# A change to a kernel

A Trainium2 kernel in Tile. Each change is traced through the code before it is run; then its result is given, and at the end why.

## The reference

~~~python
import numpy as np
import jax
import jax.numpy as jnp
def _softmax(x, axis=-1):
    return jax.nn.softmax(x, axis=axis)
def _gelu(x):
    return jax.nn.gelu(x, approximate=True)
def _silu(x):
    return jax.nn.silu(x)
def _sigmoid(x):
    return jax.nn.sigmoid(x)
def _layernorm(x, axis=-1, eps=1e-5):
    m = jnp.mean(x, axis=axis, keepdims=True)
    v = jnp.var(x, axis=axis, keepdims=True)
    return (x - m) / jnp.sqrt(v + eps)
def _scatter_add(tgt, idx, src, axis=0):
    return tgt.at[idx].add(src)
def _segment_sum(src, seg, n):
    return jax.ops.segment_sum(src, seg, n)
kernel_name = 'mk_conv_preact_d2_conv_nchw8_5b6c1f'
def setup_inputs(seed: int = 0):
    np.random.seed(seed)
    _w = jnp.asarray
    def _rec_inputs():
        import jax
        import jax.numpy as jnp
        _gk = jax.random.key(seed)
        x = 0.4999 + 0.2886 * jax.random.normal(jax.random.fold_in(_gk, 1), (32, 8, 256, 256), jnp.float32)
        return x
    x = _rec_inputs()
    def _L0_conv_setup():
        import jax, jax.numpy as jnp
        import numpy as np
        B, C_IN, C_OUT, HID, H, W = (32, 8, 8, 128, 256, 256)
        R, EPS, BETA, STEPS = (3.9, 0.3, 0.15, 15)
        GATE_HID = 8
        def _conv(x, w, b=None, groups=1):
            kh, kw = (w.shape[-2], w.shape[-1])
            y = jax.lax.conv_general_dilated(x, w, window_strides=(1, 1), padding=[(kh // 2, kh // 2), (kw // 2, kw // 2)], dimension_numbers=('NCHW', 'OIHW', 'NCHW'), feature_group_count=groups)
            if b is not None:
                y = y + b[None, :, None, None]
            return y
        key = jax.random.key(seed)
        ks = jax.random.split(key, 10)
        x = jax.random.uniform(ks[0], (B, C_IN, H, W), dtype=jnp.float32)
        K_raw = jnp.abs(jax.random.uniform(ks[1], (C_OUT, 1, 3, 3), dtype=jnp.float32))
        K_local = K_raw / K_raw.sum(axis=(-1, -2), keepdims=True)
        s = 0.05
        Wp = jax.random.normal(ks[2], (HID, C_IN, 3, 3), dtype=jnp.float32) * s
        bp = jax.random.normal(ks[3], (HID,), dtype=jnp.float32) * s
        Wu = jax.random.normal(ks[4], (C_OUT, HID, 1, 1), dtype=jnp.float32) * s
        bu = jax.random.normal(ks[5], (C_OUT,), dtype=jnp.float32) * s
        gate_in = C_IN + 2 * C_OUT
        Wg1 = jax.random.normal(ks[6], (GATE_HID, gate_in, 3, 3), dtype=jnp.float32) * s
        bg1 = jax.random.normal(ks[7], (GATE_HID,), dtype=jnp.float32) * s
        Wg2 = jax.random.normal(ks[8], (C_OUT, GATE_HID, 1, 1), dtype=jnp.float32) * s
        bg2 = jax.random.normal(ks[9], (C_OUT,), dtype=jnp.float32) * s
        return dict(x=x, K_local=K_local, Wp=Wp, bp=bp, Wu=Wu, bu=bu, Wg1=Wg1, bg1=bg1, Wg2=Wg2, bg2=bg2)
    _L0_conv_all = _L0_conv_setup()
    _L0_conv_in = {k: v for k, v in _L0_conv_all.items() if k in ('K_local', 'Wp', 'bp', 'Wu', 'bu', 'Wg1', 'bg1', 'Wg2', 'bg2', )}
    del _L0_conv_all
    def _L1_conv_setup():
        import jax
        import jax.numpy as jnp
        from jax import lax
        import numpy as np
        MAX_Q = 127.0
        def _quantize(v, scale):
            return jnp.clip(jnp.round(v * scale), -MAX_Q, MAX_Q)
        key = jax.random.key(seed)
        kx, kw, kb = jax.random.split(key, 3)
        x = jax.random.normal(kx, (32, 8, 384, 384), dtype=jnp.float32)
        weight = jax.random.normal(kw, (8, 8, 3, 3), dtype=jnp.float32) * 0.1
        bias = jax.random.normal(kb, (8,), dtype=jnp.float32) * 0.01
        return {'x': x, 'weight': weight, 'bias': bias}
    _L1_conv_all = _L1_conv_setup()
    _L1_conv_in = {k: v for k, v in _L1_conv_all.items() if k in ('weight', 'bias', )}
    del _L1_conv_all
    return {
        "x": x,
        "L0_conv_K_local": _L0_conv_in["K_local"],
        "L0_conv_Wp": _L0_conv_in["Wp"],
        "L0_conv_bp": _L0_conv_in["bp"],
        "L0_conv_Wu": _L0_conv_in["Wu"],
        "L0_conv_bu": _L0_conv_in["bu"],
        "L0_conv_Wg1": _L0_conv_in["Wg1"],
        "L0_conv_bg1": _L0_conv_in["bg1"],
        "L0_conv_Wg2": _L0_conv_in["Wg2"],
        "L0_conv_bg2": _L0_conv_in["bg2"],
        "L1_conv_weight": _L1_conv_in["weight"],
        "L1_conv_bias": _L1_conv_in["bias"],
    }
def reference(x, L0_conv_K_local, L0_conv_Wp, L0_conv_bp, L0_conv_Wu, L0_conv_bu, L0_conv_Wg1, L0_conv_bg1, L0_conv_Wg2, L0_conv_bg2, L1_conv_weight, L1_conv_bias):
    import jax
    import jax.numpy as jnp
    def _L0_conv_ref(x, K_local, Wp, bp, Wu, bu, Wg1, bg1, Wg2, bg2):
        import jax, jax.numpy as jnp
        import numpy as np
        B, C_IN, C_OUT, HID, H, W = (32, 8, 8, 128, 256, 256)
        R, EPS, BETA, STEPS = (3.9, 0.3, 0.15, 15)
        GATE_HID = 8
        def _conv(x, w, b=None, groups=1):
            kh, kw = (w.shape[-2], w.shape[-1])
            y = jax.lax.conv_general_dilated(x, w, window_strides=(1, 1), padding=[(kh // 2, kh // 2), (kw // 2, kw // 2)], dimension_numbers=('NCHW', 'OIHW', 'NCHW'), feature_group_count=groups)
            if b is not None:
                y = y + b[None, :, None, None]
            return y
        drive = x[:, :C_OUT]
        grid = drive
        for _ in range(STEPS):
            mapped = R * grid * (1.0 - grid)
            local = _conv(mapped, K_local, groups=C_OUT)
            physics = (1.0 - EPS) * mapped + EPS * local
            grid = (1.0 - BETA) * physics + BETA * drive
        cml_out = jnp.clip(grid, 0.0001, 1.0 - 0.0001)
        h = jax.nn.relu(_conv(x, Wp, bp))
        nca_out = jax.nn.sigmoid(_conv(h, Wu, bu))
        gin = jnp.concatenate([x, cml_out, nca_out], axis=1)
        g = jax.nn.sigmoid(_conv(jax.nn.relu(_conv(gin, Wg1, bg1)), Wg2, bg2))
        return g * cml_out + (1.0 - g) * nca_out
    def _L1_conv_ref(x, weight, bias):
        import jax
        import jax.numpy as jnp
        from jax import lax
        import numpy as np
        MAX_Q = 127.0
        def _quantize(v, scale):
            return jnp.clip(jnp.round(v * scale), -MAX_Q, MAX_Q)
        sx = MAX_Q / jnp.max(jnp.abs(x))
        sw = MAX_Q / jnp.max(jnp.abs(weight))
        qx = _quantize(x, sx)
        qw = _quantize(weight, sw)
        out_i32 = lax.conv_general_dilated(qx, qw, window_strides=(1, 1), padding=[(1, 1), (1, 1)], lhs_dilation=(1, 1), rhs_dilation=(1, 1), dimension_numbers=('NCHW', 'OIHW', 'NCHW'))
        out = out_i32 / (sx * sw)
        return out + bias[None, :, None, None]
    def _gn(v, G=4, eps=1e-5):
        B_, C_, H_, W_ = v.shape
        g = v.reshape(B_, G, C_ // G, H_, W_)
        m = jnp.mean(g, axis=(2, 3, 4), keepdims=True)
        s = jnp.var(g, axis=(2, 3, 4), keepdims=True)
        return ((g - m) / jnp.sqrt(s + eps)).reshape(v.shape)
    def _ln_c(v, eps=1e-6):
        m = jnp.mean(v, axis=1, keepdims=True)
        s = jnp.var(v, axis=1, keepdims=True)
        return (v - m) / jnp.sqrt(s + eps)
    def _ln_t(v, eps=1e-5):
        m = jnp.mean(v, axis=-1, keepdims=True)
        s = jnp.var(v, axis=-1, keepdims=True)
        return (v - m) / jnp.sqrt(s + eps)
    def _to_tokens(v):
        B_, C_, H_, W_ = v.shape
        return v.reshape(B_, C_, H_ * W_).transpose(0, 2, 1)
    def _from_tokens(t, like):
        B_, C_, H_, W_ = like.shape
        return t.transpose(0, 2, 1).reshape(B_, C_, H_, W_)
    x = x + _L0_conv_ref(_gn(x), L0_conv_K_local, L0_conv_Wp, L0_conv_bp, L0_conv_Wu, L0_conv_bu, L0_conv_Wg1, L0_conv_bg1, L0_conv_Wg2, L0_conv_bg2)
    x = x + _L1_conv_ref(_gn(x), L1_conv_weight, L1_conv_bias)
    return x
~~~

## The kernel

This version passes the check below. Parts that the changes do not touch are left out, as marked.

~~~python
from contextlib import ExitStack
import numpy as np
import concourse.bass as bass
import concourse.tile as tile
from concourse import mybir
from concourse._compat import with_exitstack
F32 = mybir.dt.float32
BF16 = mybir.dt.bfloat16
F32R = mybir.dt.float32r
AF = mybir.ActivationFunctionType
ALU = mybir.AluOpType
AX = mybir.AxisListType
DRAM = bass.MemoryType.DRAM
PSUM = bass.MemoryType.PSUM
P = 128
C = 8
H = W = 256
HID = 128
R_CML, EPS_CML, BETA, STEPS = 3.9, 0.3, 0.15, 15
GN_EPS = 1e-5
MAX_Q = 127.0
ROUND = 1.5 * 2.0**23
NB = 19
STEP = 14
PW = W + 2
PROWS = 268
ROW = 2 * C * PW
PART = PROWS * C * W
R4 = 32
NT = 9
TSTEP = 28
NJ = W // 4
# ... lines 33 to 57 stand in the diff
    for g in range(4):
        k[:, K_GRP + g] = c // 2 == g
    return k
def _patches(kl):
    q, r = np.arange(P) // R4, 2 * (np.arange(P) % 16) + np.arange(P) // 16 % 2
    dq, ky = q[:, None] - q[None, :], r[:, None] - r[None, :] + 1
    upper = (q >= 2)[:, None] & np.ones((P, P), bool)
    kxs = [dq + 2, dq, np.where(upper, dq - 2, dq + 4)]
    out, centre = np.zeros((P, kl.shape[0], 3, P), np.float32), np.zeros((P, 3, P), np.float32)
    for i, kx in enumerate(kxs):
        ok = (kx >= 0) & (kx <= 2) & (ky >= 0) & (ky <= 2)
        for c in range(kl.shape[0]):
            out[:, c, i, :] = np.where(ok, kl[c][ky.clip(0, 2), kx.clip(0, 2)], 0.0)
# ... lines 71 to 73 left out
def kernel_body(
# ... lines 75 to 82 left out
    wg1: bass.AP,
# ... lines 84 to 87 left out
    out: bass.AP,
):
    nc = tc.nc
    B = x.shape[0]
    V, S, G, T = nc.vector, nc.scalar, nc.gpsimd, nc.tensor
    def dram_ap(t, offset, dims):
# ... lines 94 to 101 stand in the diff
    junk = cp.tile([P, 2], F32, name="junk")
# ... lines 103 to 109 stand in the diff
    wp_lo = cp.tile([P, 3, HID], F32R, name="wp_lo")
    wu_z = cp.tile([HID, 56], F32, name="wu_z")
    bp_sb = cp.tile([P, 1], F32, name="bp_sb")
    bv = cp.tile([P, 4], F32, name="bv")
    sw = cp.tile([P, 1], F32, name="sw")
    mean_y = cp.tile([P, B], F32, name="mean_y")
    rstd_y = cp.tile([P, B], F32, name="rstd_y")
    dev_y = cp.tile([P, B], F32, name="dev_y")
    zt = cp.tile([P, 64], F32, name="zt")
    xp_s = [dp.tile([PROWS, 2, C, PW], F32, name=f"xp_s{i}") for i in range(NBUF)]
    gs_s = [dp.tile([3, PROWS, C, W], F32, name=f"gs_s{i}") for i in range(NBUF)]
    y_s = [dp.tile([PROWS, C, W], F32, name=f"y_s{b}") for b in range(B)]
    with tc.tile_pool(name="prep", bufs=1) as pp, tc.tile_pool(name="prep2", bufs=2) as pp2:
        kt = pp.tile([P, K_COLS], F32, name="kt")
        nc.sync.dma_start(kt, konst)
# ... lines 125 to 127 left out
        nc.sync.dma_start(gw, wg1)
# ... lines 129 to 133 left out
        nc.sync.dma_start(wp32, wp)
        V.tensor_copy(wp_hi, wp32)
        V.tensor_tensor(wp_lo, wp32, wp_hi.bitcast(F32), ALU.subtract)
        G.memset(wu_z, 0.0)
        nc.sync.dma_start(wu_z[:, 24:32], wu)
        nc.sync.dma_start(bp_sb, bp)
# ... lines 140 to 164 stand in the diff
        V.tensor_scalar(kc, kc, lin * (1.0 - EPS_CML), None, ALU.mult)
        for c in range(C):
            V.scalar_tensor_tensor(lw[:, c], lw[:, c], lin * EPS_CML, kc, ALU.mult, ALU.add)
        def blocks(dst, src, off):
            for dy in range(3):
                t = kt[:, K_M + dy * P : K_M + (dy + 1) * P].rearrange("p (r o) -> p r o", o=C)
                w = src[:, off(dy) : off(dy) + C].unsqueeze(1).to_broadcast([P, 16, C])
                if dy == 0:
                    V.tensor_tensor(dst.rearrange("p (r o) -> p r o", o=C), t, w, ALU.mult)
                else:
                    tmp = pp2.tile([P, P], F32, name="tmp", tag="tmp")
                    V.tensor_tensor(tmp.rearrange("p (r o) -> p r o", o=C), t, w, ALU.mult)
                    V.tensor_tensor(dst, dst, tmp, ALU.add)
        V.tensor_tensor(
            gw2.rearrange("p (r o) -> p r o", o=C),
            kt[:, K_M + P : K_M + 2 * P].rearrange("p (r o) -> p r o", o=C),
            g2.unsqueeze(1).to_broadcast([P, 16, C]),
            ALU.mult,
        )
        wmax = pp.tile([P, 1], F32, name="wmax")
        V.tensor_reduce(wmax, wl, AX.X, ALU.max, apply_absolute_value=True)
        wall = pp.tile([P, 1], F32, name="wall")
        G.partition_all_reduce(wall, wmax, P, bass.bass_isa.ReduceOp.max)
        V.reciprocal(sw, wall)
        V.tensor_scalar(sw, sw, MAX_Q, None, ALU.mult)
        V.tensor_scalar(wl, wl, sw, None, ALU.mult)
        V.tensor_scalar(wl, wl, ROUND, ROUND, ALU.add, ALU.subtract)
        V.tensor_scalar(wl, wl, MAX_Q, -MAX_Q, ALU.min, ALU.max)
        for dx in range(3):
            t32 = pp2.tile([P, P], F32, name="t32", tag="t32")
            blocks(t32, wl, lambda dy: (dy * 3 + dx) * C)
            V.tensor_copy(qw[:, dx, :], t32)
    with ExitStack() as one:
        one.enter_context(tc.manual_schedule(engines={mybir.EngineType.PE}))
# ... lines 199 to 215 stand in the diff
        d_a = [fixed([P, TU, NJ], f"d_a{i}") for i in range(4)]
        d_b = [fixed([P, TU, NJ + 1], f"d_b{i}") for i in range(4)]
        for t in m_a:
            G.memset(t[:, :, 0], 0.0)
            G.memset(t[:, :, NJ + 1], 0.0)
        for t in d_b:
            G.memset(t[:, :, 0], 0.0)
            G.memset(t[:, :, NJ], 0.0)
        def normalise(jobs):
            def begin(b, gs):
                xrs = []
                for g in gs:
                    xr = xp.tile([P, 2, 2, W], F32, name="xr", tag="xr")
                    nc.sync.dma_start(
                        xr.rearrange("p c h w -> p (c h) w"),
                        dram_ap(x, (b * C + 2 * g) * H * W, [[W, P], [P * W, 4], [1, W]]),
                    )
                    xrs.append(xr)
                return b, gs, xrs
            def take(b, gs, xrs):
                mv = st.tile([P, 2, 2], F32, name="mv", tag="mv")
                stats = st.tile([P, 2, 2, 6], F32, name="stats", tag="stats")
                for i, xr in enumerate(xrs):
                    for j in range(2):
                        V.bn_stats(stats[:, i, j, :], xr[:, j].rearrange("p h w -> p (h w)"))
                    V.bn_aggr(mv[:, i, :], stats[:, i].rearrange("p j s -> p (j s)"))
                return b, gs, xrs, mv
            def scale(b, gs, xrs, mv):
                n = len(gs)
                m = mean_x[:, b, gs[0] : gs[0] + n]
                pm = ps_c.tile([P, 512], F32, name="pm", tag="pt")
                T.matmul(pm[:, 0:n], avg, mv[:, :n, 0], start=True, stop=True)
                V.tensor_copy(m, pm[:, 0:n])
# ... lines 249 to 274 left out
            def end(b, gs, xrs, e):
# ... lines 276 to 278 left out
                rstd = rstd_x[:, b, gs[0] : gs[0] + n]
                V.tensor_scalar(rstd, pv[:, 0:n], GN_EPS, None, ALU.add)
                G.tensor_tensor(rstd, rstd, mhalf[:, 0:n], ALU.pow)
                for g, xr in zip(gs, xrs):
                    flat = xr.rearrange("p c h w -> p (c h w)")
# ... lines 284 to 299 left out
            ahead = None
            for job in [*jobs, None]:
# ... lines 302 to 307 left out
                ahead = take(*now) if job else None
                yield 0.5
        NG = B // GB
        ready = set()
        def lattice(g):
            def load(u):
                c, out, dmas = u % C, [], []
                assert all((u // C * GB + i, c // 2) in ready for i in range(GB))
                for s in range(2):
                    i = (2 * u + s) % 4
                    da, db = d_a[i], d_b[i]
                    for k in range(2):
                        src = gs_s[((u // C) * GB + 2 * s + k) % NBUF]
# ... lines 321 to 342 left out
            def store(b, c, fmt, t, k):
                dmas = []
                for q in range(4):
                    o = 1 if fmt == "b" and q == 0 else 0
                    phase = (q if fmt == "a" else (q + 3) % 4) * NJ
                    for odd in range(2):
                        part = R4 * q + 16 * odd
# ... lines 350 to 386 left out
            for c in range(C):
                u = g * C + c
                ds = units[u]
                for step in range(STEPS):
# ... lines 391 to 395 left out
                    for i, ts in enumerate(tiles):
# ... lines 397 to 402 left out
                        for part in range(3):
                            for s, a2b, n, pt in jobs:
# ... lines 405 to 409 left out
                                T.matmul(
                                    pt[half], lw[:, c, k, half], beside if part == 2 else own,
                                    start=part < 2, stop=part > 0,
                                )
                        for s, a2b, n, pt in jobs:
                            gt = gp.tile([P, 6 * (NJ + 1)], F32, name="gt", tag="gt")
                            gt = gt[:, : 6 * n].rearrange("p (t j) -> p t j", j=n)
                            d = ds[s][1 if a2b else 0]
                            V.scalar_tensor_tensor(gt, pt, FLOOR, d[:, ts, :], ALU.max, ALU.add)
                            if step == STEPS - 1:
                                V.tensor_scalar(d[:, ts, :], gt, 0.0001, 1.0 - 0.0001, ALU.max, ALU.min)
                                continue
                            to = m_b[s][:, ts, :] if a2b else m_a[s][:, ts, 1 : 1 + NJ]
                            V.scalar_tensor_tensor(to, gt, 1.0, gt, ALU.subtract, ALU.mult)
                            if a2b:
                                edge = m_b[s][:, ts, 0 : NJ + 1 : NJ]
                                G.tensor_tensor(
                                    edge, edge, junk.unsqueeze(1).to_broadcast([P, 6, 2]), ALU.mult
                                )
                        for s, a2b, n, pt in jobs:
                            for k in range(2):
                                if i != k + 1:
                                    continue
                                if step == STEPS - 1:
                                    b = g * GB + 2 * s + k
                                    later.extend(store(b, c, "b" if a2b else "a", ds[s][1 if a2b else 0], k))
                                elif not a2b:
                                    exchange(m_a[s], k)
                        if step == STEPS - 1 and u + 1 in units:
                            begin(units[u + 1], ts)
                        background(3)
                    yield 5.91
# ... lines 442 to 484 stand in the diff
                                stop=(dx == 2 and w is wp_lo),
                            )
# ... lines 487 to 509 stand in the diff
                        acc.rearrange("p (k j q) -> p k q j", k=2, q=4),
                        AF.Sigmoid, bias=bv[:, 2:3],
                    )
# ... lines 513 to 568 stand in the diff
            for i, t in enumerate((mean_x, rstd_x)):
                V.tensor_tensor(pick, t[:, b, :], grp, ALU.mult)
                V.tensor_reduce(sc[:, i : i + 1], pick, AX.X, ALU.add)
# ... lines 572 to 603 stand in the diff
        PARTS = (
            (1, slice(0, 256), slice(0, 256)),
            (0, slice(64, 256), slice(0, 192)),
            (0, slice(1, 64), slice(192, 255)),
            (2, slice(0, 192), slice(64, 256)),
# ... lines 609 to 720 stand in the diff
                yield from gen
        def together(main, t_main, filler, t_filler):
            done_m = done_f = 0.0
            for w in main:
                done_m += w
                while filler and done_f * t_main < done_m * t_filler:
# ... lines 727 to 730 left out
            if filler:
                for _ in filler:
                    pass
        def both(a, t_a, b, t_b):
            done_a = done_b = 0.0
            while a or b:
# ... lines 737 to 741 left out
                    done_a += w
                else:
                    w = next(b, None)
                    if w is None:
                        b = None
# ... lines 747 to 753 stand in the diff
                yield from f(b)
        units, later, issued, stored, sums = {}, [], [0], {}, []
        def after(g, gen):
            while issued[0] < stored[g]:
                yield 4.0
            yield from gen
        T_NCA, T_GATE, T_PREP, T_LATTICE = 520.0, 158.0, 34.0, 8 * 45 * 1.97
        for _ in prep(0, ((0,),)):
            pass
        for g in range(NG):
            fill, t = images(nca, g), T_NCA
            if g:
                fill, t = both(fill, t, after(g - 1, images(gate, g - 1)), T_GATE), t + T_GATE
# ... lines 767 to 773 stand in the diff
        for _ in images(gate, NG - 1):
            pass
        while sums:
            sums.pop(0)()
    with ExitStack() as two:
        two.enter_context(tc.manual_schedule())
        pool = lambda name, bufs, **kw: two.enter_context(
            tc.tile_pool(name=name, bufs=bufs, reuse_waits="tile", **kw)
# ... lines 782 to 784 left out
        def load(b):
            y = yp.tile([P, NB, W], F32, name="yb", tag="yb")
            (nc.sync if b < 4 else nc.scalar).dma_start(
                y, dram_ap(y_s[b], 0, [[W, P], [STEP * C * W, NB], [1, W]])
# ... lines 789 to 792 left out
        V.tensor_reduce(gmax, dev_y, AX.X, ALU.max)
        gall = sp.tile([P, 1], F32, name="gall")
        G.partition_all_reduce(gall, gmax, P, bass.bass_isa.ReduceOp.max)
        sx = sp.tile([P, 1], F32, name="sx")
        V.reciprocal(sx, gall)
        V.tensor_scalar(sx, sx, MAX_Q, None, ALU.mult)
        inv = sp.tile([P, 1], F32, name="inv")
        V.tensor_tensor(inv, sx, sw, ALU.mult)
        V.reciprocal(inv, inv)
        qs = sp.tile([P, B], F32, name="qs")
# ... lines 803 to 809 stand in the diff
            G.memset(t[:, :, PW - 1], 0.0)
        HALVES = ((0, 10), (10, NB))
        def scaled(b, y, h):
            h0, h1 = HALVES[h]
            t = tp.tile([P, 10, W], F32, name="tq", tag="tq")[:, : h1 - h0, :]
            V.tensor_scalar(
                t, y[:, h0:h1, :], mean_y[:, b : b + 1], qs[:, b : b + 1], ALU.subtract, ALU.mult
            )
            V.tensor_scalar(t, t, ROUND, ROUND - MAX_Q, ALU.add, ALU.max)
            return t
        def quantised(b, t, h):
            for k0, k1 in ((0, 10),) if h == 0 else ((0, 8), (8, 9)):
                V.tensor_scalar(
                    qt[b % 2][h][:, k0:k1, 1 : 1 + W], t[:, k0:k1, :], ROUND + MAX_Q, ROUND,
                    ALU.min, ALU.subtract,
                )
        def convolved(b, h):
            h0, h1 = HALVES[h]
            o = op.tile([P, 10, W], F32, name="ob", tag="ob")
            for k0 in range(0, h1 - h0, 2):
# ... lines 830 to 832 left out
                runs = [(0, n, qw)]
                if h0 + k0 == 0:
                    runs = [(0, 1, qwm[:, 0]), (1, n, qw)]
                elif h0 + k0 == NB - 1:
                    runs = [(0, 1, qwm[:, 1])]
                for i, j, w in runs:
                    for dx in range(3):
                        T.matmul(
                            pt[:, i:j, :], w[:, dx, :],
# ... lines 842 to 846 left out
        def store(queue, b, o, h, ks):
            for k in ks:
                rows = STEP if k < NB - 1 else 4
                queue.dma_start(
                    dram_ap(out, b * C * H * W + STEP * k * W, [[W, rows], [H * W, C], [1, W]]),
                    o[C : C + rows * C, k - HALVES[h][0], :],
                )
        last = None
        for b in range(B + 1):
# ... lines 856 to 860 left out
            if last:
                i, os_ = last
                yi = ys.pop(i)
                for h, (h0, h1) in enumerate(HALVES):
                    o = os_[h][:, : h1 - h0, :]
                    V.tensor_tensor(o, o, yi[:, h0:h1, :], ALU.add)
                store(nc.sync, i, os_[0], 0, range(0, 10))
                store(nc.sync, i, os_[1], 1, range(10, 13))
            done = last
            if b < B:
                last = b, [convolved(b, h) for h in range(2)]
            if done:
                i, os_ = done
# ... lines 874 to 878 left out
    L0_conv_Wg2, L0_conv_bg2, L1_conv_weight, L1_conv_bias,
):
    import concourse.bacc as bacc
    from concourse.bass_utils import run_bass_kernel_spmd
    a = np.asarray
# ... lines 884 to 894 stand in the diff
    for q in (0, 64):
        wp[q : q + 48] = np.stack([w24, w24], axis=1).reshape(48, 3, HID)
    bvec = np.stack([a(L0_conv_bg1), a(L0_conv_bg2), a(L0_conv_bu), a(L1_conv_bias)], axis=1)
    ins = {
        "x": a(x),
# ... lines 900 to 903 left out
        "wu": a(L0_conv_Wu).reshape(C, HID).T,
        "wg1": wg1,
        "wg2": rep(a(L0_conv_Wg2).reshape(C, C).T),
        "w1": rep(w1),
        "bp": a(L0_conv_bp).reshape(HID, 1),
        "bvec": rep(bvec),
    }
    ins = {k: np.ascontiguousarray(v) for k, v in ins.items()}
    nc = bacc.Bacc("TRN2", target_bir_lowering=False, num_devices=1)
    aps = [
        nc.dram_tensor(f"in_{k}_dram", v.shape, mybir.dt.from_np(v.dtype), kind="ExternalInput").ap()
        for k, v in ins.items()
    ]
    aps.append(nc.dram_tensor("out_0_dram", a(x).shape, F32, kind="ExternalOutput").ap())
# ... lines 918 to 921 left out
~~~

## The check

Each version is built for the chip and then run in the instruction-level simulator with its race detector on. The run must end, and the outputs must be finite and agree with the reference within bounds. A version can fail by a data race, a semaphore race, a deadlock, NaN or inf, wrong values, a read of memory that it has not written, or a refusal by the build. The simulator fills memory that was never written with NaN and refuses most reads of bytes that still belong to an earlier tile. Tile gives a tile its slot at its first write; tiles of one tag take their slots in the order in which the code first writes them, while other ready work may be reordered; a deadlock over slots is found when the kernel is built.

## Change 1, to the kernel above

~~~diff
--- before.py
+++ after.py
@@ -33,25 +33,18 @@
 GB = 4
 NBUF = 3 * GB
 FLOOR = -1.0e12
-K_M, K_SEL, K_MASK, K_JUNK, K_GRP = 0, 384, 768, 773, 775
-K_COLS = 779
-NG8 = 11
-NBH = 32
+K_M, K_SEL, K_MASK, K_JUNK, K_GRP = 0, 384, 512, 514, 516
+K_COLS = 520
+NT8 = 8
 def _constants():
     r, c = np.arange(P) // C, np.arange(P) % C
     k = np.zeros((P, K_COLS), np.float32)
     for dy in range(3):
         k[:, K_M + dy * P : K_M + (dy + 1) * P] = r[:, None] - r[None, :] == dy - 1
-    n = 2 * H * W
     same = (c[:, None] // 2) == (c[None, :] // 2)
-    i, ro = np.arange(P) // 32, np.arange(P) % 32 // C
-    full = ro < 3
-    valid = (full, full & (i < 3), full & ((i < 2) | ((i == 2) & (ro == 0))))
-    for j, (mask, cols) in enumerate(zip(valid, (20.0 * W, 1.0 * W, 1.0 * W))):
-        k[:, K_SEL + j * P : K_SEL + (j + 1) * P] = same * mask[:, None] * (cols / n)
-        k[:, K_MASK + j] = mask
-    k[:, K_MASK + 3] = r >= 1
-    k[:, K_MASK + 4] = r <= 4
+    k[:, K_SEL : K_SEL + P] = same / 32.0
+    k[:, K_MASK + 0] = r >= 1
+    k[:, K_MASK + 1] = r <= 4
     q = np.arange(P) // R4
     k[:, K_JUNK + 0] = q >= 1
     k[:, K_JUNK + 1] = q == 0
@@ -94,8 +87,8 @@
         return bass.AP(t.tensor, t.offset + offset, dims)
     cp = ctx.enter_context(tc.tile_pool(name="const", bufs=1))
     dp = ctx.enter_context(tc.tile_pool(name="scratch", bufs=1, space=DRAM))
-    masks = cp.tile([P, 5], F32, name="masks")
-    sel = cp.tile([P, 3, P], F32, name="sel")
+    masks = cp.tile([P, 2], F32, name="masks")
+    sel = cp.tile([P, P], F32, name="sel")
     avg = cp.tile([P, P], F32, name="avg")
     mhalf = cp.tile([P, 4], F32, name="mhalf")
     lw = cp.tile([P, C, 3, P], F32, name="lw")
@@ -103,7 +96,7 @@
     grp = cp.tile([P, 4], F32, name="grp")
     mean_x = cp.tile([P, B, 4], F32, name="mean_x")
     rstd_x = cp.tile([P, B, 4], F32, name="rstd_x")
-    gw = cp.tile([P, 3, NBH], F32, name="gw")
+    gw = cp.tile([96, 3, 96], F32, name="gw")
     gw2 = cp.tile([P, P], F32, name="gw2")
     qw = cp.tile([P, 3, P], BF16, name="qw")
     wp_hi = cp.tile([P, 3, HID], F32R, name="wp_hi")
@@ -140,25 +133,25 @@
         nc.sync.dma_start(bv, bvec)
         G.memset(zt, 0.0)
         borders = []
-        for t, at, n, w in (
-            *((t, 0, 2 * C, PW) for t in xp_s),
-            *((t, j * PART, C, W) for t in gs_s for j in range(3)),
-            *((t, 0, C, W) for t in y_s),
+        for t, at, n, w, rows in (
+            *((t, 0, 2 * C, PW, ((0, 1), (257, 1))) for t in xp_s),
+            *((t, j * PART, C, W, ((0, 1), (257, 1))) for t in gs_s for j in range(3)),
+            *((t, 0, C, W, ((0, 1), (257, 5), (262, 5), (267, 1))) for t in y_s),
         ):
             k = 64 if w == W else 43
-            for row, m in ((0, 1), (257, 5), (262, 5), (267, 1)):
+            for row, m in rows:
                 borders.append(
                     (
                         dram_ap(t, at + row * n * w, [[w, m * n], [k, w // k], [1, k]]),
                         zt[: m * n, :k].unsqueeze(1).to_broadcast([m * n, w // k, k]),
                     )
                 )
-        for _ in range(4 * GB):
+        for _ in range(2 * NBUF):
             nc.scalar.dma_start(*borders.pop(0))
-        V.tensor_copy(masks, kt[:, K_MASK : K_MASK + 5])
+        V.tensor_copy(masks, kt[:, K_MASK : K_MASK + 2])
         V.tensor_copy(junk, kt[:, K_JUNK : K_JUNK + 2])
         V.tensor_copy(grp, kt[:, K_GRP : K_GRP + 4])
-        V.tensor_copy(sel, kt[:, K_SEL : K_SEL + 3 * P].rearrange("p (j m) -> p j m", m=P))
+        V.tensor_copy(sel, kt[:, K_SEL : K_SEL + P])
         G.memset(avg, 1.0 / P)
         G.memset(mhalf, -0.5)
         lin = -R_CML * (1.0 - BETA)
@@ -199,17 +192,14 @@
         pool = lambda name, bufs, **kw: one.enter_context(
             tc.tile_pool(name=name, bufs=bufs, reuse_waits="tile", **kw)
         )
-        hp, xp, sp2, gp, gip = pool("hp", 12), pool("xp", 4), pool("sp2", 1), pool("gp", 3), pool("gip", 2)
-        st, imp, wk, wk1, np_ = pool("st", 2), pool("imp", 3), pool("wk", 2), pool("wk1", 2), pool("np", 1)
+        hp, xp, sp2, gp, gip = pool("hp", 8), pool("xp", 3), pool("sp2", 1), pool("gp", 3), pool("gip", 2)
+        st, imp, wk, np_ = pool("st", 2), pool("imp", 2), pool("wk", 2), pool("np", 1)
         ps_c, ps_a = pool("ps_c", 6, space=PSUM), pool("ps_a", 2, space=PSUM)
         fixed = lambda shape, name, dt=F32: np_.tile(shape, dt, name=name)
         hi, lo = fixed([P, 2, 2, PW], "hi", F32R), fixed([P, 2, 2, PW], "lo", F32R)
-        mixes = [fixed([P, 3, 2, W], f"mix{i}") for i in range(2)]
         for t in (hi, lo):
             for w in (0, PW - 1):
                 G.memset(t[:, :, :, w].bitcast(F32), 0.0)
-        for t in mixes:
-            G.memset(t, 0.0)
         TU = 2 * NT
         m_a = [fixed([P, TU, NJ + 2], f"m_a{i}") for i in range(2)]
         m_b = [fixed([P, TU, NJ + 1], f"m_b{i}") for i in range(2)]
@@ -442,43 +432,27 @@
             stored[g] = issued[0] + len(later)
             if g == NG - 1:
                 background(len(later))
-        ROWS = ((2, 4, 10, 12, 3, 5, 11, 13), (1, 6, 8, 14, 7, 9))
-        FIRST, LAST = (2, 4, 10, 12), (1, 7, 9, 14)
-        RUNS = (
-            (((2, 4, 0),), ((10, 4, 0),)),
-            (((6, 2, 0), (1, 1, 2)), ((8, 2, 0), (14, 1, 2))),
-        )
-        def rows(b, p, part):
-            im = imp.tile([P, 2, 4, PW], F32R, name="im", tag="im")
-            if p == 9:
+        ORDER = ((0, 4, 1, 5), (2, 6, 3, 7))
+        def rows(b, t):
+            im = imp.tile([P, 2, 8, PW], F32R, name="im", tag="im")
+            for k in range(2):
                 for q in range(2):
                     nc.sync.dma_start(
-                        im.bitcast(F32)[64 * q : 64 * q + 48, 0, :2, :],
-                        dram_ap(xp_s[b % NBUF], (252 + 2 * q) * ROW, [[PW, 48], [ROW, 2], [1, PW]]),
+                        im.bitcast(F32)[64 * q : 64 * q + 48, k],
+                        dram_ap(
+                            xp_s[b % NBUF], (32 * t + 16 * k + 8 * q) * ROW, [[PW, 48], [ROW, 8], [1, PW]]
+                        ),
                     )
-                return im
-            for q, runs in enumerate(RUNS[part]):
-                for first, n, at in runs:
-                    for k in range(2):
-                        nc.sync.dma_start(
-                            im.bitcast(F32)[64 * q : 64 * q + 48, k, at : at + n, :],
-                            dram_ap(
-                                xp_s[b % NBUF],
-                                (28 * p + STEP * k + first - 1) * ROW,
-                                [[PW, 48], [ROW, n], [1, PW]],
-                            ),
-                        )
             return im
         loaded = {}
         def nca(b):
             def hidden(pair):
                 phs = [ps_c.tile([P, 512], F32, name="ph", tag="pt") for _ in pair]
-                n = pair[0].shape[1] * W
                 for dx in range(3):
                     for w in (wp_hi, wp_lo):
                         for i, (ph, rhs) in enumerate(zip(phs, pair)):
                             T.matmul(
-                                ph[:, :n].rearrange("p (h w) -> p h w", w=W),
+                                ph.rearrange("p (h w) -> p h w", w=W),
                                 w[64 * i : 64 * i + 48, dx, :],
                                 rhs[:, :, dx : dx + W],
                                 start=(dx == 0 and w is wp_hi),
@@ -487,23 +461,18 @@
                 hs = []
                 for ph in phs:
                     h = hp.tile([P, 512], F32, name="h", tag="h")
-                    S.activation(h[:, :n], ph[:, :n], AF.Relu, bias=bp_sb)
+                    S.activation(h, ph, AF.Relu, bias=bp_sb)
                     hs.append(h)
                 return hs
-            def place(acc, rr, h, cols, first, last):
-                g, i = rr // 4, rr % 4
-                T.matmul(
-                    acc[32 * g : 32 * g + 32, :cols], wu_z[:, 24 - 8 * i : 56 - 8 * i], h,
-                    start=first, stop=last,
-                )
-            def products(acc, part, hs):
-                for rr in ROWS[part]:
-                    place(acc, rr, hs[rr], 512, rr in FIRST, rr in LAST)
             pend = done = None
             def drain():
-                acc, p, part, hs = pend
-                products(acc, part, hs)
-                if part == 1:
+                acc, t, i, hs = pend
+                for g in range(4):
+                    T.matmul(
+                        acc[32 * g : 32 * g + 32], wu_z[:, 24 - 8 * i : 56 - 8 * i], hs[4 * g + i],
+                        start=(i == 0), stop=(i == 3),
+                    )
+                if i == 3:
                     o = wk.tile([P, 2, W], F32, name="nca", tag="nca", bufs=2)
                     S.activation(
                         o.rearrange("p k (q j) -> p k q j", q=4),
@@ -513,56 +482,34 @@
                     return (
                         dram_ap(
                             gs_s[b % NBUF],
-                            2 * PART + (2 * STEP * p + 1) * C * W,
-                            [[W, STEP * C], [STEP * C * W, 2], [1, W]],
+                            2 * PART + (32 * t + 1) * C * W,
+                            [[W, P], [16 * C * W, 2], [1, W]],
                         ),
-                        o[C : 15 * C],
+                        o,
                     )
-            ahead = loaded.pop(b, None) or rows(b, 0, 0)
-            for p in range(9):
-                for part in range(2):
-                    im = ahead
-                    ahead = rows(b, p + part, 1 - part)
+            ahead = loaded.pop(b, None) or rows(b, 0)
+            for t in range(NT8):
+                im = ahead
+                acc = ps_a.tile([P, 512], F32, name="acc", tag="acc")
+                for i in range(4):
                     hs = {}
-                    for i in range(4 - part):
-                        two = hidden([im[64 * q : 64 * q + 48, :, i, :] for q in range(2)])
-                        for q, runs in enumerate(RUNS[part]):
-                            first, n, at = runs[0] if i < runs[0][1] else runs[1]
-                            hs[first + i - at] = two[q]
-                        if i == 1 and pend:
-                            if done:
-                                nc.sync.dma_start(*done)
-                            done = drain()
-                            pend = None
-                            yield 4.8
-                        elif i == 1 or i == 3 - part:
-                            yield 1.4 * (i % 2 + 1)
-                    if part == 0:
-                        acc = ps_a.tile([P, 512], F32, name="acc", tag="acc")
-                    pend = (acc, p, part, hs)
-            im = ahead
-            if all((b + 1, g) in ready for g in range(4)):
-                loaded[b + 1] = rows(b + 1, 0, 0)
-            two = hidden([im[64 * q : 64 * q + 48, 0, :2, :] for q in range(2)])
-            yield 1.4
-            if done:
-                nc.sync.dma_start(*done)
-            nc.sync.dma_start(*drain())
-            yield 2.0
-            acc = ps_a.tile([P, 512], F32, name="acc", tag="acc")
-            for rr in (1, 4, 2, 3):
-                i = rr - 1
-                place(acc, rr, two[i // 2][:, (i % 2) * W : (i % 2) * W + W], W, rr in (1, 4), rr in (3, 4))
-            o = wk.tile([P, 2, W], F32, name="nca", tag="nca", bufs=2)
-            S.activation(
-                o[:40, 0, :].rearrange("p (q j) -> p q j", q=4),
-                acc[:40, :W].rearrange("p (j q) -> p q j", q=4),
-                AF.Sigmoid, bias=bv[:40, 2:3],
-            )
-            nc.sync.dma_start(
-                dram_ap(gs_s[b % NBUF], 2 * PART + 253 * C * W, [[W, 4 * C], [1, W]]), o[C : 5 * C, 0, :]
-            )
-            yield 0.5
+                    for n in (i, i + 4):
+                        hs[n], hs[n + 8] = hidden([im[64 * q : 64 * q + 48, :, n, :] for q in range(2)])
+                    if i == 2:
+                        if done:
+                            nc.sync.dma_start(*done)
+                            done = None
+                        if t < NT8 - 1:
+                            ahead = rows(b, t + 1)
+                        elif all((b + 1, g) in ready for g in range(4)):
+                            loaded[b + 1] = rows(b + 1, 0)
+                    if pend:
+                        done = drain() or done
+                    pend = (acc, t, i, hs)
+                    yield 3.7
+            done = drain()
+            yield 0.9
+            nc.sync.dma_start(*done)
         def scales(b):
             sc = st.tile([P, 3], F32, name="sc", tag="sc")
             pick = st.tile([P, 4], F32, name="pick", tag="pick")
@@ -572,32 +519,34 @@
             V.reciprocal(sc[:, 2:3], sc[:, 1:2])
             return sc
         def stage(b, t):
-            gin = gip.tile([P, 8, W], F32, name="gin", tag="gin")
-            for j in range(3):
+            src = gs_s[b % NBUF]
+            gin = gip.tile([96, 8, W], F32, name="gin", tag="gin")
+            for j in range(2):
                 nc.sync.dma_start(
-                    gin[40 * j : 40 * j + 40],
-                    dram_ap(gs_s[b % NBUF], j * PART + 24 * t * C * W, [[W, 40], [3 * C * W, 8], [1, W]]),
+                    gin[48 * j : 48 * j + 48],
+                    dram_ap(src, j * PART + 32 * t * C * W, [[W, 48], [4 * C * W, 8], [1, W]]),
                 )
-            mix = mixes[(NG8 * b + t) % 2]
-            for i in range(8):
+            gnc = gip.tile([96, 4, W], F32, name="gnc", tag="gnc")
+            for h in range(2):
                 nc.sync.dma_start(
-                    mix[32 * (i // 2) : 32 * (i // 2) + 24, :, i % 2, :],
-                    dram_ap(
-                        gs_s[b % NBUF], (24 * t + 3 * i + 1) * C * W, [[W, 24], [PART, 3], [1, W]]
-                    ),
+                    gnc[48 * h : 48 * h + 48],
+                    dram_ap(src, 2 * PART + (32 * t + 4 * h) * C * W, [[W, 48], [8 * C * W, 4], [1, W]]),
                 )
-            return gin, mix
-        natural = lambda t: t.rearrange("p k (j q) -> p k q j", q=4)
-        phased = lambda t: t.rearrange("p k (q j) -> p k q j", q=4)
-        def arrange(sc, gin, mix):
-            d = wk1.tile([P, 2, W], F32, name="d", tag="d")
-            f = wk1.tile([P, 2, W], F32, name="f", tag="f")
-            G.tensor_tensor(natural(d), phased(mix[:, 1]), phased(mix[:, 2]), ALU.subtract)
-            S.activation(
-                natural(f), phased(mix[:, 0]), AF.Identity, bias=sc[:, 0:1], scale=sc[:, 2:3]
-            )
-            G.tensor_tensor(natural(f), natural(f), phased(mix[:, 2]), ALU.add)
-            return gin, d, f
+            mix = gip.tile([P, 3, 2, W], F32, name="mix", tag="mix")
+            for k in range(2):
+                nc.sync.dma_start(
+                    mix[:, :, k, :],
+                    dram_ap(src, (32 * t + 16 * k + 1) * C * W, [[W, P], [PART, 3], [1, W]]),
+                )
+            return gin, gnc, mix
+        flat = lambda t: t.rearrange("p k w -> p (k w)")
+        def arrange(sc, mix):
+            d = wk.tile([P, 512], F32, name="d", tag="d", bufs=1)
+            f = wk.tile([P, 512], F32, name="f", tag="f", bufs=1)
+            G.tensor_tensor(d, flat(mix[:, 1]), flat(mix[:, 2]), ALU.subtract)
+            S.activation(f, flat(mix[:, 0]), AF.Identity, bias=sc[:, 0:1], scale=sc[:, 2:3])
+            G.tensor_tensor(f, f, flat(mix[:, 2]), ALU.add)
+            return d, f
         staged = {}
         def begin_gate(b):
             return scales(b), stage(b, 0)
@@ -609,112 +558,96 @@
             (2, slice(192, 255), slice(1, 64)),
         )
         def gate(b):
-            st_a = st.tile([P, 10, 6], F32, name="st_a", tag="st_a")
-            st_b = st.tile([P, 2, 6], F32, name="st_b", tag="st_b")
-            mx = st.tile([P, 12], F32, name="mx", tag="mx")
-            mn = st.tile([P, 12], F32, name="mn", tag="mn")
+            stats = st.tile([P, NT8, 6], F32, name="st_y", tag="st_y")
+            mx = st.tile([P, NT8], F32, name="mx", tag="mx")
+            mn = st.tile([P, NT8], F32, name="mn", tag="mn")
             def finish(t, r1, d, f):
                 pg = ps_c.tile([P, 512], F32, name="pg", tag="pt")
                 for i in range(4):
                     col = slice(32 * i, 32 * i + 32)
                     T.matmul(pg[col], gw2[:, col], r1, start=True, stop=True)
-                y = wk.tile([P, 2, W], F32, name="gate", tag="gate", bufs=2)
-                S.activation(
-                    natural(y), phased(pg.rearrange("p (k w) -> p k w", w=W)), AF.Sigmoid, bias=bv[:, 1:2]
+                gt = wk.tile([P, 512], F32, name="gate", tag="gate", bufs=1)
+                S.activation(gt, pg, AF.Sigmoid, bias=bv[:, 1:2])
+                V.tensor_tensor(gt, gt, d, ALU.mult)
+                y = wk.tile([P, 512], F32, name="y", tag="y", bufs=2)
+                V.tensor_tensor(
+                    y.rearrange("p (k j q) -> p k q j", k=2, q=4),
+                    gt.rearrange("p (k q j) -> p k q j", k=2, q=4),
+                    f.rearrange("p (k q j) -> p k q j", k=2, q=4),
+                    ALU.add,
                 )
-                V.tensor_tensor(y, y, d, ALU.mult)
-                V.tensor_tensor(y, y, f, ALU.add)
-                to_store = []
-                for i in range(4):
-                    row = 24 * t + 6 * i
-                    for k, n in ((0, 2),) if row + 6 <= H else ((0, 1), (1, 1)):
-                        rows = min(3, H - row - 3 * k)
-                        if rows > 0:
-                            to_store.append(
-                                (
-                                    dram_ap(
-                                        y_s[b],
-                                        (row + 3 * k + 1) * C * W,
-                                        [[W, rows * C], [3 * C * W, n], [1, W]],
-                                    ),
-                                    y[32 * i : 32 * i + rows * C, k : k + n, :],
-                                )
-                            )
-                for k, n in ((0, 2),) if t < NG8 - 1 else ((0, 1), (1, 1)):
-                    part = y[:, k : k + n, :].rearrange("p k w -> p (k w)")
-                    V.bn_stats(st_a[:, t, :] if n == 2 else st_b[:, k, :], part)
-                    V.tensor_reduce(mx[:, t + k : t + k + 1], part, AX.X, ALU.max)
-                    V.tensor_reduce(mn[:, t + k : t + k + 1], part, AX.X, ALU.min)
-                return to_store
-            def put(dmas):
-                for d in dmas:
-                    nc.sync.dma_start(*d)
-            last, done = None, ()
+                V.bn_stats(stats[:, t, :], y)
+                V.tensor_reduce(mx[:, t : t + 1], y, AX.X, ALU.max)
+                V.tensor_reduce(mn[:, t : t + 1], y, AX.X, ALU.min)
+                return (
+                    dram_ap(y_s[b], (32 * t + 1) * C * W, [[W, P], [16 * C * W, 2], [1, W]]),
+                    y.rearrange("p (k w) -> p k w", w=W),
+                )
+            last = done = None
             if b not in staged:
                 staged[b] = begin_gate(b)
                 yield 2.0
-                sc, one = staged[b]
-                staged[b] = sc, arrange(sc, *one)
             sc, ahead = staged.pop(b)
-            for t in range(NG8):
-                gin, d, f = ahead
-                if last:
-                    put(done)
-                    done = finish(*last)
+            for t in range(NT8):
+                gin, gnc, mix = ahead
                 pa = ps_a.tile([P, 512], F32, name="pa", tag="acc")
                 three = pa.rearrange("p (k w) -> p k w", w=W)
                 for n, (dx, to, of) in enumerate(PARTS):
                     for i in range(4):
                         T.matmul(
-                            three[32 * i : 32 * i + 32, :, to], gw[:120, dx, :],
-                            gin[:120, 2 * i : 2 * i + 2, of],
-                            start=(n == 0), stop=(n == len(PARTS) - 1),
+                            three[32 * i : 32 * i + 32, :, to], gw[:, dx, :32], gin[:, i::4, of],
+                            start=(n == 0), stop=False,
                         )
-                r1 = wk.tile([P, 512], F32, name="r1", tag="r1")
+                if last:
+                    if done:
+                        nc.sync.dma_start(*done)
+                    done = finish(*last)
+                yield 2.6 + 0.9 * bool(last)
+                for n, (dx, to, of) in enumerate(PARTS):
+                    for i in range(2):
+                        T.matmul(
+                            three[64 * i : 64 * i + 64, :, to], gw[:, dx, 32:], gnc[:, i::2, of],
+                            start=False, stop=(n == len(PARTS) - 1),
+                        )
+                r1 = wk.tile([P, 512], F32, name="r1", tag="r1", bufs=1)
                 S.activation(r1, pa, AF.Relu, bias=bv[:, 0:1])
-                last = (t, r1, d, f)
-                if t < NG8 - 1:
-                    ahead = arrange(sc, *stage(b, t + 1))
+                last = (t, r1, *arrange(sc, mix))
+                if t < NT8 - 1:
+                    ahead = stage(b, t + 1)
                 elif (b + 1) % GB:
-                    sc, one = begin_gate(b + 1)
-                    staged[b + 1] = sc, arrange(sc, *one)
+                    staged[b + 1] = begin_gate(b + 1)
                 if sums:
                     sums.pop(0)()
-                yield 3.5
-            put(done)
+                yield 1.3
+            if done:
+                nc.sync.dma_start(*done)
             done = finish(*last)
             yield 0.9
-            put(done)
-            means_of = st.tile([P, 3, 2], F32, name="means_of", tag="means_of")
-            e = st.tile([P, 3], F32, name="e2", tag="e2")
+            nc.sync.dma_start(*done)
+            mv = st.tile([P, 2], F32, name="mv_y", tag="mv_y")
+            e = st.tile([P, 1], F32, name="e2", tag="e2")
             m, rstd = mean_y[:, b : b + 1], rstd_y[:, b : b + 1]
-            def total(parts):
+            def total(a):
                 pm = ps_c.tile([P, 512], F32, name="pm", tag="pt")
-                for j in range(3):
-                    T.matmul(pm[:, 0:1], sel[:, j], parts(j), start=(j == 0), stop=(j == 2))
+                T.matmul(pm[:, 0:1], sel, a, start=True, stop=True)
                 return pm[:, 0:1]
             def gather():
-                V.bn_aggr(means_of[:, 0, :], st_a.rearrange("p k s -> p (k s)"))
-                for j in range(2):
-                    V.bn_aggr(means_of[:, 1 + j, :], st_b[:, j, :])
+                V.bn_aggr(mv, stats.rearrange("p k s -> p (k s)"))
             def means():
-                V.tensor_copy(m, total(lambda j: means_of[:, j, 0:1]))
-                V.tensor_scalar(e, means_of[:, :, 0], m, None, ALU.subtract)
+                V.tensor_copy(m, total(mv[:, 0:1]))
+                V.tensor_tensor(e, mv[:, 0:1], m, ALU.subtract)
                 V.tensor_tensor(e, e, e, ALU.mult)
-                V.tensor_tensor(e, e, means_of[:, :, 1], ALU.add)
+                V.tensor_tensor(e, e, mv[:, 1:2], ALU.add)
             def deviations():
-                V.tensor_scalar(rstd, total(lambda j: e[:, j : j + 1]), GN_EPS, None, ALU.add)
+                V.tensor_scalar(rstd, total(e), GN_EPS, None, ALU.add)
                 G.tensor_tensor(rstd, rstd, mhalf[:, 0:1], ALU.pow)
-                d = st.tile([P, 2, 3], F32, name="dv", tag="dv")
-                for i, (t, op) in enumerate(((mx, ALU.max), (mn, ALU.min))):
-                    V.tensor_reduce(d[:, i, 0:1], t[:, 0:10], AX.X, op)
-                    V.tensor_copy(d[:, i, 1:3], t[:, 10:12])
+                d = st.tile([P, 2], F32, name="dv", tag="dv")
+                V.tensor_reduce(d[:, 0:1], mx, AX.X, ALU.max)
+                V.tensor_reduce(d[:, 1:2], mn, AX.X, ALU.min)
                 V.tensor_scalar(d, d, m, None, ALU.subtract)
-                V.tensor_scalar(d[:, 1], d[:, 1], -1.0, None, ALU.mult)
-                V.tensor_tensor(d[:, 0], d[:, 0], d[:, 1], ALU.max)
-                V.tensor_tensor(d[:, 0], d[:, 0], masks[:, 0:3], ALU.mult)
-                V.tensor_reduce(d[:, 1, 0:1], d[:, 0], AX.X, ALU.max)
-                V.tensor_tensor(dev_y[:, b : b + 1], d[:, 1, 0:1], rstd, ALU.mult)
+                V.tensor_scalar(d[:, 1:2], d[:, 1:2], -1.0, None, ALU.mult)
+                V.tensor_tensor(d[:, 0:1], d[:, 0:1], d[:, 1:2], ALU.max)
+                V.tensor_tensor(dev_y[:, b : b + 1], d[:, 0:1], rstd, ALU.mult)
             sums.extend((gather, means, deviations))
         def chain(*gens):
             for gen in gens:
@@ -747,7 +680,7 @@
                         continue
                     done_b += w
                 yield w
-        def prep(g, groups=((0, 1), (2, 3))):
+        def prep(g, groups=((0,), (1,), (2,), (3,))):
             return normalise([(b, gs) for gs in groups for b in range(g * GB, g * GB + GB)])
         def images(f, g):
             for b in range(g * GB, g * GB + GB):
@@ -767,7 +700,7 @@
             if g + 1 < NG:
                 fill, t = both(fill, t, prep(g + 1), T_PREP), t + T_PREP
             if g == 0:
-                fill, t = chain(prep(0, ((1,), (2, 3))), fill), t + 30.0
+                fill, t = chain(prep(0, ((1,), (2,), (3,))), fill), t + 30.0
             together(lattice(g), T_LATTICE, fill, t)
             while borders:
                 nc.sync.dma_start(*borders.pop(0))
@@ -803,7 +736,7 @@
         V.tensor_scalar(qs, rstd_y, sx, None, ALU.mult)
         qwm = sp.tile([P, 2, 3, P], BF16, name="qwm")
         for i in range(2):
-            V.tensor_scalar(qwm[:, i], qw, masks[:, 3 + i : 4 + i], None, ALU.mult)
+            V.tensor_scalar(qwm[:, i], qw, masks[:, i : i + 1], None, ALU.mult)
         qt = [[qp.tile([P, n, PW], BF16, name=f"qt{i}{j}") for j, n in enumerate((10, 9))] for i in range(2)]
         for t in (*qt[0], *qt[1]):
             G.memset(t[:, :, 0], 0.0)
@@ -884,11 +817,14 @@
     rep = lambda v: np.tile(v, (16, 1))
     kloc, kcen = _patches(a(L0_conv_K_local).reshape(C, 3, 3))
     g5 = a(L0_conv_Wg1).reshape(C, 3, C, 3, 3).transpose(1, 3, 2, 4, 0)
-    wg1 = np.zeros((P, 3, NBH), np.float32)
-    for src in range(3):
-        for out_row in range(3):
-            at = 40 * src + C * out_row
-            wg1[at : at + 24, :, C * out_row : C * out_row + C] = g5[src].reshape(24, 3, C)
+    wg1 = np.zeros((96, 3, 96), np.float32)
+    for ro in range(4):
+        for src in range(2):
+            at = 48 * src + C * ro
+            wg1[at : at + 24, :, C * ro : C * ro + C] = g5[src].reshape(24, 3, C)
+        for h in range(2):
+            at, to = 48 * h + C * ro, 32 + 32 * h + C * ro
+            wg1[at : at + 24, :, to : to + C] = g5[2].reshape(24, 3, C)
     w1 = a(L1_conv_weight).transpose(1, 2, 3, 0).reshape(C, 72)
     w24 = a(L0_conv_Wp).transpose(2, 1, 3, 0)
     wp = np.zeros((P, 3, HID), np.float32)
~~~

### Trace

1. Diff inventory.
- Constants: `K_SEL` shrinks to one 128-column block; masks, junk and grp move to 512, 514, 516; `K_COLS` is 520.
- Const tiles: `masks` [P,2], `sel` [P,P], `gw` [96,3,96].
- Borders: xp and gs get rows 0 and 257 only; y keeps all rows; 24 are issued early.
- Pools: `hp` 8, `xp` 3, `imp` 2, `wk1` and `mixes` gone.
- `rows`/`nca`: 8 blocks of 32 rows, `im` [P,2,8,PW].
- `stage`/`arrange`: `gin`, `gnc`, `mix` in `gip`; `d` and `f` with one buffer.
- `gate`: 8 trips; `pa` is built in two parts around a yield; statistics are simpler.
- `prep`: single groups. `qwm`: mask index `i`. Host: new `wg1`.

2. Constants. M fills 0..383, sel 384..511, masks 512..513, junk 514..515, grp 516..519. `masks` column 0 is `r >= 1` and column 1 is `r <= 4`, the old columns 3 and 4, and `masks[:, i : i + 1]` reads them. The printed readers agree. Left-out lines cannot be checked for removed names.

3. Borders. xp contributes 12*2 = 24 entries and comes first, so `range(2 * NBUF)` issues exactly all xp borders. What is the highest xp row read? `32*t + 16*k + 8*q` gives 224+16+8 = 248, plus n = 7 and ky = 2: row 257, which is zeroed. Row 0 is now read at t = 0, even for a prefetched image; its border is among the 24. The gs rows: `gin` reaches 224+28+5 = 257, `gnc` 224+4+24+5 = 257, `mix` 225+16+15 = 256. The gs borders are issued at the latest by `while borders` after lattice 0, and gates start at g = 1. For the lattice, nine tiles of 32 rows at step 28 end at 28*8+32 = 256. The load lines are left out. Stage two reads y to 252+15 = 267; y borders 257..261, 262..266 and 267 remain.

4. NCA indexing. ROW is 16*PW, so 48 partitions are three rows of 16. `im[64q.., k, n]` serves image row 32t+16k+8q+n. `hs[n], hs[n + 8] = hidden(...)` matches q = 0 and 1. Trip i = 1 makes keys 1, 9, 5, 13, and `hs[4 * g + i]` asks for 1, 5, 9, 13. `wu_z[:, 24-8i:56-8i]` places the weights at column 8i, so row 4g+i lands at partition 32g+8i. The store `[[W, P], [16*C*W, 2], [1, W]]` at row 32t+1 agrees. Each quadrant starts once at i = 0 over all 512 columns and then accumulates; the clear covers the bank on that quadrant only, so the four g do not disturb one another.

5. Does `hp` with 8 buffers lock the ordered PE stream? Trip 0 writes four h. Trip 1 writes four more, then drains trip 0. Trip 2 needs slots that the drain already placed ahead of it has released. The same holds at t = 7, and the final `done = drain()` empties the last four. For `im`: block t+1 loads at i = 2 of block t, into the slot of block t-1, whose last matmuls are earlier. At t = 7 the slot goes to `loaded[b + 1]`. Two live tiles suffice.

6. `done` in nca: the drain at t = 1, i = 0 returns a tuple; i = 1 and i = 2 return None, but `drain() or done` keeps what is there. At i = 2 the store is issued before that drain and `done` is cleared. The last block's tuple comes from the final drain with i = 3. All eight blocks are stored.

7. Gate convolution. `gin` block n starts at padded row 32t+4n; `gin[:, i::4]` picks n = i and i+4, output rows 4i+ro and 16+4i+ro. Weights sit at partition 48*src+8*ro for 24 partitions (ro = 3 ends at 48), columns 8*ro. For `gnc`, half h and block n start at 32t+4h+8n; `i::2` takes n = i and i+2, so output partition 64i+32h+8ro+c holds row 8i+4h+ro of half k. Columns `32 + 32*h + C*ro` give the same. Operands are 96 partitions from 0, output starts 0/32/64/96 with 32 columns and 0/64 with 64, N at most 512 fp32: legal.

8. Are the has_written bits right when 32-wide and 64-wide matmuls share the bank? The first PARTS entry writes columns 0..255 of both k with start=True in each of four quadrants. The Trainium skill's PSUM page says `first_mm` clears the bank on the written quadrants and later matmuls add where bits are set. No later write to `pa` has start, and `finish` between the parts writes `pg`, another live tile in `ps_c` and so another bank. Row tiles are the same throughout. The sums are correct.

9. Slots in `ps_a`. `pa` now stays open across `yield 2.6 + ...`, so an nca `acc` can open and close meanwhile. Could several acc tiles exhaust two slots? nca has one unfinished acc at a time and gate one pa; each earlier acc is released by its sigmoid, which needs no later PE work. Two slots cover both, since slots come from a free pool. This is the tightest point.

10. Single buffers: r1(t) is read by `finish` in trip t+1, placed before the `gnc` matmuls, and r1(t+1) follows them. d(t) and f(t) are last read in the same `finish`, before `arrange` of t+1. `y` has two buffers and its store is issued before the next `finish`. `gip` holds blocks t and t+1 only.

11. Layout. `mix`, `pa`, `d`, `f` and `gt` are all phased (q j); the final add writes `(k j q)` viewed as k q j, giving natural order at 4j+q. Values: nca + g*(cml-nca) + x, as required.

12. Statistics. A group has 2 channels by 16 rows = 32 partitions, each with 8*512 values; `same / 32.0` averages them. `e` is the squared deviation plus the variance, giving the right group variance. `mx` and `mn` cover columns 0..7, all written. `sums` pops at trips 0 to 2 of the next image, and `st_y`, `mx`, `mn` have two slots; the next-but-one image writes later. The tail pops the rest.

13. Prep. Jobs now hold one xr instead of two, so 3 slots cover more jobs than 4 did. Group 0 is done for four images first, then 1, 2, 3, the order in which the lattice asserts them. The loop body is left out, and pacing changes only when jobs come; `together` exhausts the filler.

14. Space per partition: hp -8192, xr -4096, im +8256, mixes -12288, gip +20480, wk and wk1 -4096, gw +768, sel -1024. The sum is -192, and the `st` tiles shrink too. The passing version fitted, so this fits.

15. Weighing. No printed access reads unwritten rows, no slot cycle closes, and the index maps agree at first, middle and last blocks. The riskiest new access is the `gnc` accumulation into a `pa` held open over a yield; the start=(n == 0) matmuls over all columns and the second `ps_a` slot close it. Remaining doubt lies in left-out lines and slot pacing. The forecast is a pass.

Verdict before the run: it passes the check (chance of passing: 85 in 100).

### Result

The version passed the check.

## Why change 1 passed

A near version produced NaN or inf:

~~~text
NonfiniteError: gs_s0_94 has 47104 nan elements, 95.83333333333334%
~~~

From that version to this one:

~~~diff
--- before.py
+++ after.py
@@ -499,4 +499,5 @@
                         if done:
                             nc.sync.dma_start(*done)
+                            done = None
                         if t < NT8 - 1:
                             ahead = rows(b, t + 1)
@@ -504,5 +505,5 @@
                             loaded[b + 1] = rows(b + 1, 0)
                     if pend:
-                        done = drain()
+                        done = drain() or done
                     pend = (acc, t, i, hs)
                     yield 3.7
~~~

The easiest place to break was the store of the NCA result. `drain()` returns its pair only when its `i` is 3. For block t-1 that happens at trip i = 0 of block t, but the pair is issued at i = 2. At i = 1 another drain runs and returns None. `done = drain() or done` keeps the pair through that trip, so the store goes out. The rule is in the code itself.

The near version assigned `done = drain()`. Its i = 1 drain wiped the pair, `if done:` at i = 2 saw None, and only the last block's store after the loop was issued. Blocks 0 to 6 never reached plane 2 of `gs_s`.

The message matches in count. The first `gnc` load is 48 partitions by 4 by 256, which is 49152 elements, or 24 rows of 2048. Only border row 0 among them had been written: 23 * 2048 = 47104, which is 95.83 percent. The message names a `gs_s0` tile; that this first half is the load concerned is likely, from the count.

The added `done = None` prevents nothing on its own here, because the next block's i = 0 drain replaces the pair before the next issue. A version with `or done` alone was not run.

On a chip. No chip run of this version is shown, and a pass in the simulator leaves that open.

The trace in hindsight. The forecast was right. Step 6 decided it: it ran the drain at i = 0, 1 and 2 and closed on `drain() or done`, the expression the near version lacks. Recounts hold: the xp row limit 257, the 24 early borders, `hs` keys 1, 9, 5, 13, and the space sum of -192 bytes. Step 9 argued the two `ps_a` slots from a free pool, and the build and run settle that in the simulator. Steps 3 and 13 rested partly on left-out lines of the lattice load and the prep loop; the pass settles those doubts for this version. The Trainium skill's PSUM page carries step 8.

To carry over. When a software-pipelined loop carries a pending store in a variable that a helper reassigns, run every trip between the one that produces it and the one that issues it, and check what the helper returns on the trips that produce nothing.
